# A change to a kernel

A Trainium2 kernel in raw Bass. Each change is traced through the code before it is run; then its result is given, and at the end why.

## The inputs

From the reference program:

~~~python
kernel_name = 'mk_decoder_preln_d1_seqx_r4_fb8ff1'
~~~

The reference program's inputs, by name, type and shape:

~~~text
x: float32 [64, 128, 256]
ctx_1024: float32 [64, 128, 256]
mask_BxSxS2_ik1: int32 [64, 128, 128]
L0_attn_w_q: float32 [256, 256]
L0_attn_w_k: float32 [256, 64]
L0_attn_w_v: float32 [256, 64]
L0_attn_w_o: float32 [256, 256]
L0_attn_g: float32 [256]
L0_xattn_Wq: float32 [1024, 256]
L0_xattn_bq: float32 [1024]
L0_xattn_Wk: float32 [1024, 256]
L0_xattn_bk: float32 [1024]
L0_xattn_Wv: float32 [1024, 256]
L0_xattn_bv: float32 [1024]
L0_xattn_Wo: float32 [256, 1024]
L0_xattn_bo: float32 [256]
L0_ffn_weight: float32 [256, 256]
L0_ffn_bias: float32 [256]
~~~

## The kernel

This version passes the check below. Parts that the changes do not touch are left out, as marked.

~~~python
from contextlib import ExitStack
import numpy as np
import concourse.bass as bass
from concourse import mybir
F32 = mybir.dt.float32
F32R = mybir.dt.float32r
BF16 = mybir.dt.bfloat16
I32 = mybir.dt.int32
ALU = mybir.AluOpType
ACT = mybir.ActivationFunctionType
AX_X = mybir.AxisListType.X
P = 128
B, S, D = 64, 128, 256
KC = D // P
PAIR = 2
UNITS = B // PAIR
HEADS, KV, DH = 16, 4, 16
DX = 1024
XC = DX // P
GROUPS = 4
W = PAIR * D
# ... lines 22 to 33 left out
MAGIC = 1.5 * 2.0 ** 20
# ... lines 35 to 46 stand in the diff
    def back(self, k):
        return Step(self.n - k, self.mod - k)
    def live(self):
        return not isinstance(self.n, int) or 0 <= self.n < UNITS
def at_least(eng, sem, n):
    if not isinstance(n, int) or n > 0:
        eng.wait_ge(sem, n)
# ... lines 54 to 65 left out
def decoder_layer(nc, x_d, ctx_d, mask_d, wq_d, wk_d, wv_d, wo_d, g_d, Wq_d, bq_d, Wk_d, bk_d,
                  Wv_d, bv_d, Wo_d, bo_d, fw_d, fb_d, const_d, out_d):
    with ExitStack() as stack:
        def sb(name, shape, dt=F32):
            return stack.enter_context(nc.sbuf_tensor(name, [P] + shape, dt))
        def sem(name):
            return stack.enter_context(nc.semaphore(name))
        const = sb("const", [C_END])
        ident = const[:, C_ID:C_ID + P]
        rope_q = const[:, C_RQ:C_RQ + P]
        rope_k = const[:, C_RK:C_RK + 2 * P].rearrange("p (v n) -> p v n", v=2)
        ident_bf = sb("ident_bf", [P], BF16)
# ... lines 78 to 88 stand in the diff
        u_0 = sb("u_0", [1])
# ... lines 90 to 96 stand in the diff
        x = sb("x", [4, PAIR, D])
# ... lines 98 to 100 left out
        stats = sb("stats", [3, PAIR, 6])
# ... lines 102 to 111 stand in the diff
        kS = sb("kS", [2, 2, 2, PAIR, P], F32R)
        V = sb("V", [2, PAIR, KV, 2 * DH])
        top = sb("top", [PAIR, GROUPS, 2, 2])
        topN = sb("topN", [PAIR, 2, P], BF16)
        topT = sb("topT", [PAIR, 2, P], BF16)
# ... lines 117 to 124 stand in the diff
        e_bias = sb("e_bias", [2, PAIR])
        a = sb("a", [2, PAIR, P])
# ... lines 127 to 133 stand in the diff
        inv_scale = sb("inv_scale", [PAIR * NB])
# ... lines 135 to 143 stand in the diff
        Wk = place_a[:, XC * D:].rearrange("p (j n) -> p j n", **chunks)
        Wv = place_b[:, 0:XC * D].rearrange("p (j n) -> p j n", **chunks)
        Wo = place_b[:, XC * D:].rearrange("p (j n) -> p j n", j=KC)
# ... lines 147 to 153 stand in the diff
        x1, x1b, xn2, xn3 = (place_c[:, k * 2 * W:(k + 1) * 2 * W]
                             .rearrange("p (r b n) -> p r b n", r=2, b=PAIR) for k in range(4))
# ... lines 156 to 162 stand in the diff
        y_out = [sem(f"y_out{r}") for r in range(2)]
        stacked = [sem(f"stacked{r}") for r in range(2)]
        attn_in, Wo_in, score_in, value_in, rest_in = (
# ... lines 166 to 171 stand in the diff
        rstd_done = [sem(f"rstd_done{i}") for i in range(3)]
        xn_done = [sem(f"xn_done{i}") for i in range(3)]
        v_done = sem("v_done")
        high_done = [sem("q_high_done"), sem("k_high_done")]
        low_done = [sem("q_low_done"), sem("k_low_done")]
        s1_done = [sem(f"s1_done{b}") for b in range(PAIR)]
        max_done = [sem(f"max_done{b}") for b in range(PAIR)]
        hi_done = [sem(f"hi_done{b}") for b in range(PAIR)]
        top_done = [sem(f"top_done{b}") for b in range(PAIR)]
        s2_done = [sem(f"s2_done{b}") for b in range(PAIR)]
# ... lines 182 to 188 stand in the diff
        quant = sem("quant")
        quo_done, rnd_done = sem("quo_done"), sem("rnd_done")
        xd_done = sem("xd_done")
        set_pool, set_dve = sem("set_pool"), sem("set_dve")
        set_pe, set_act = sem("set_pe"), sem("set_act")
# ... lines 194 to 197 left out
        block = stack.enter_context(nc.Block())
# ... lines 199 to 205 stand in the diff
                return w.rearrange("(c p) n -> p c n", c=c)
            def row_everywhere(v):
                return v.rearrange("(a n) -> a n", a=1).broadcast_to([P, D])
            def load_x(t):
                at_least(sp, out["wo"], t.n - 3)
                sp.dma_start(x[:, t.mod, :, :], x_u[t.n]).then_inc(x_in[t.mod], 16)
            load_x(Step(0, 0))
            sp.dma_start(const[:], const_d).then_inc(attn_in, 16)
# ... lines 214 to 221 stand in the diff
                sp.dma_start(b_cols[:, n, :], b_d.rearrange("(p j) -> p j", j=XC)).then_inc(score_in, 16)
            for w, w_d, arrived in ((Wq, Wq_d, score_in), (Wk, Wk_d, score_in), (Wv, Wv_d, value_in)):
                sp.dma_start(w[:], w_d.rearrange("(p j) n -> p j n", j=XC)).then_inc(arrived, 16)
            sp.dma_start(y_bias[:], row_everywhere(bo_d)).then_inc(rest_in, 16)
            sp.dma_start(f_bias[:], row_everywhere(fb_d)).then_inc(rest_in, 16)
            sp.dma_start(fw[:], rows(fw_d, KC)).then_inc(rest_in, 16)
            sp.dma_start(wo[:], rows(wo_d, KC)).then_inc(rest_in, 16)
# ... lines 229 to 268 left out
        def _(pe):
            mm, tr = nc.tensor.matmul, nc.tensor.transpose
            def score_side():
# ... lines 272 to 278 left out
                pe.wait_ge(set_act, 1)
                for c in range(KC):
                    for j in range(XC):
# ... lines 282 to 288 stand in the diff
                              start=(j == 0), stop=(j == XC - 1))
                for j in range(XC):
                    last = mm(ps_s[:, 1, D:D + 1], b_wide[:, 0, j, :], b_cols[:, 0, j:j + 1],
                              start=(j == 0), stop=(j == XC - 1))
                for c in range(KC):
                    for j in range(XC):
                        last = mm(ps_s[:, 1, D + 1 + c:D + 2 + c], Wk[:, j, c * P:(c + 1) * P],
# ... lines 296 to 305 stand in the diff
                                  WoT[:, j, :], start=(j == 0), stop=(j == XC - 1))
                last.then_inc(set_pe, 1)
                for j in range(XC):
                    last = mm(ps_f[:, 3, 0:D], b_wide[:, 1, j, :], WoT[:, j, :],
# ... lines 310 to 334 stand in the diff
                v = t.back(lag)
                if not v.live():
                    return
                at_least(pe, ready, count(v))
                bank_free(t, name)
                for c in range(KC):
                    for b in range(PAIR):
                        k = c * PAIR + b
                        last = tr(bank(name)[:, k * P:(k + 1) * P], src(v, b, c), ident)
                last.then_inc(done[name], 1)
            def products(t, lag, name, lhsT, w, waits):
                v = t.back(lag)
                if not v.live():
                    return
                for sm in waits:
                    at_least(pe, sm, v.n + 1)
                bank_free(t, name)
                for b in range(PAIR):
                    for c in range(KC):
# ... lines 354 to 359 stand in the diff
                    return
                r = v.mod % 2
                if b == 0:
                    pe.wait_ge(stacked[r], STACK * (v.n - r) + 2 * STACK)
# ... lines 364 to 373 left out
            def transpose_max(t, b):
                v = t.back(2)
                if not v.live():
                    return
                name = f"mT{b}"
                pe.wait_ge(top_done[b], v.n + 1)
                bank_free(t, name)
                to = bank(name)[:, 0:P].bitcast(BF16)
                for ch in range(2):
                    last = tr(to[:, ch * P:(ch + 1) * P], topN[:, b, ch, :], ident_bf[:])
                last.then_inc(done[name], 1)
            def scores(t, b):
# ... lines 386 to 390 left out
                for g in range(GROUPS):
                    for h in range(2):
                        to = ps_s[:, g, h * 256:(h + 1) * 256]
# ... lines 394 to 396 left out
            def weighted_values(t, b):
                v = t.back(2)
                if not v.live():
                    return
# ... lines 401 to 407 stand in the diff
                    last = mm(bank(name)[32 * kv:32 * kv + 32, :], V[:, v.mod % 2, b, kv, :], pr,
                              start=True, stop=True)
                last.then_inc(done[name], 1)
            def transpose_out(t, b):
# ... lines 412 to 417 left out
                for k in range(4):
                    last = tr(bank(name)[:, k * P:(k + 1) * P], O[:, b, k * P:(k + 1) * P], ident)
                last.then_inc(done[name], 1)
            def step(t):
# ... lines 422 to 457 stand in the diff
                    pe.wait_ge(out["ot0"], t.n - 2)
                transposes(t, 3, "snT", lambda v, b, c: s[:, b, c * P:(c + 1) * P],
                           out["ot1"], lambda v: v.n + 1)
                v = t.back(4)
                if v.live():
                    pe.wait_ge(out["G"], v.n + 1)
                    bank_free(t, "e")
                    for b in range(PAIR):
                        for c in range(KC):
# ... lines 467 to 479 stand in the diff
                    bank_free(t, "aT")
                    for b in range(PAIR):
                        last = tr(bank("aT")[:, b * P:(b + 1) * P], a[:, v.mod % 2, b, :], ident)
                    last.then_inc(done["aT"], 1)
                weighted_values(t, 1)
                v = t.back(4)
                if v.live():
                    pe.wait_ge(out["aT"], v.n + 1)
                    pe.wait_ge(out["U"], v.n + 1)
                    bank_free(t, "au")
                    for b in range(PAIR):
# ... lines 491 to 503 stand in the diff
            def copy(to, src):
                return nc.scalar.activation(to, src, ACT.Copy)
            def score_side():
                for g in range(GROUPS):
                    act.wait_ge(set_pe, g + 1)
# ... lines 509 to 515 stand in the diff
                v = t.back(lag)
                if v.live():
                    act.wait_ge(done[name], v.n + 1)
# ... lines 519 to 524 stand in the diff
                    act.wait_ge(done[f"mT{b}"], v.n + 1)
                    at_least(act, s2_done[b], 4 * v.n)
                    copy(topT[:, b, :, :], bank(f"mT{b}")[:, 0:P].bitcast(BF16))\
                        .then_inc(out[f"mT{b}"], 1)
            def exps(t, b):
                v = t.back(2)
                if v.live():
                    at_least(act, done[f"pv{b}"], v.n)
                    for g in range(GROUPS):
                        act.wait_ge(s2_done[b], 4 * v.n + g + 1)
                        nc.scalar.activation(prob[:, b, g, :, :, :], ps_s[:, g, :], ACT.Exp,
                                             scale=INV_SQRT_D).then_inc(exp_done[b], 1)
            def take_values(t, b):
                v = t.back(2)
                if v.live():
                    act.wait_ge(done[f"pv{b}"], v.n + 1)
                    at_least(act, done[f"ot{b}"], v.n)
                    copy(O[:, b, :], bank(f"pv{b}")).then_inc(out[f"pv{b}"], 1)
            def step(t):
# ... lines 544 to 555 stand in the diff
                    at_least(act, done["e"], v.n - 1)
                    for c in range(KC):
                        last = nc.scalar.activation(GT[:, v.mod % 2, c, :, :],
# ... lines 559 to 569 stand in the diff
                    act.wait_ge(e_bias_done, v.n + 1)
                    at_least(act, done["aT"], v.n - 1)
                    at_least(act, a_rec_done, v.n - 1)
                    for b in range(PAIR):
                        last = nc.scalar.activation(a[:, r, b, :], em[:, r, b, :], ACT.Exp,
                                                    scale=INV_SQRT_DX, bias=e_bias[:, r, b:b + 1],
# ... lines 576 to 590 stand in the diff
# ... lines 591 to 594 left out
        def _(dve):
# ... lines 596 to 614 left out
            def round_to_step(m):
# ... lines 616 to 621 stand in the diff
                    .then_inc(set_dve, 1)
                V_.tensor_copy(ident_bf[:], ident).then_inc(set_dve, 1)
                V_.tensor_copy(sel[:], const[:, C_SEL:C_END].rearrange("p (g v n) -> p g v n",
# ... lines 625 to 631 stand in the diff
                V_.tensor_copy(G_bias[:], ps_s[:, 1, D + 1:D + 1 + KC]).then_inc(set_dve, 1)
            def value_side():
# ... lines 634 to 636 left out
                for c in range(KC):
                    V_.tensor_tensor(wo[:, c, c * P:(c + 1) * P], wo[:, c, c * P:(c + 1) * P], ident,
                                     ALU.add).then_inc(set_dve, 1)
# ... lines 640 to 654 stand in the diff
# ... lines 655 to 666 left out
            def normalise(n, v, src, to):
                r = v.mod % 2
                dve.wait_ge(rstd_done[n], v.n + 1)
                for b in range(PAIR):
                    last = V_.tensor_scalar(to[:, b, :], src[:, b, :], mv[:, n, r, b, 0:1],
                                            rstd[:, n, r, b:b + 1], ALU.subtract, ALU.mult)
                last.then_inc(xn_done[n], 1)
            def maxima(t, b):
# ... lines 675 to 684 left out
                part = topN[:, b, :, :].rearrange("p c (g v two) -> p g c v two", g=GROUPS, two=2)
# ... lines 686 to 689 left out
            def divide_by_sums(t, b):
# ... lines 691 to 696 left out
                V_.reciprocal(O_rec[:, b, :].unsqueeze(2), heads[:, :, DH:DH + 1]).then_inc(rec_done, 1)
                at_least(dve, done["snT"], v.n)
                dve.wait_ge(rec_done, 2 * v.n + b + 1)
                V_.tensor_tensor(s[:, b, :].rearrange("p (h d) -> p h d", d=DH), heads[:, :, 0:DH],
                                 wide(O_rec[:, b, :].unsqueeze(2), [P, HEADS, DH]), ALU.mult)\
                    .then_inc(out[name], 1)
# ... lines 703 to 714 stand in the diff
                w = t.back(5)
# ... lines 716 to 735 stand in the diff
# ... lines 736 to 742 left out
# ... lines 743 to 748 stand in the diff
                if v.live():
                    r = v.mod % 2
                    dve.wait_ge(mask_in[r], 8 * (v.n - r) + 16)
                    V_.tensor_scalar(masked[:, r, :], mask[:, r, :], 0, None, ALU.is_equal)\
# ... lines 753 to 766 stand in the diff
# ... lines 767 to 773 left out
                if w.live():
                    q = w.mod % 2
                    dve.wait_ge(done["wo"], w.n + 1)
                    at_least(dve, x1b_done, w.n - 1)
                    V_.tensor_tensor(x1[:, q, :, :], bank("wo"), x[:, w.mod, :, :], ALU.add)\
                        .then_inc(out["wo"], 1)
# ... lines 780 to 783 left out
                if w.live():
                    dve.wait_ge(out["wo"], w.n + 1)
                    start_moments(1, x1[:, q, :, :])
                if v.live():
                    dve.wait_ge(e_max_done, v.n + 1)
                    V_.tensor_scalar(e_bias[:, r, :], e_top[:, r, :], -INV_SQRT_DX, None, ALU.mult)\
# ... lines 790 to 798 stand in the diff
                    at_least(dve, done["trx2"], v.n - 1)
                    normalise(1, v, x1[:, r, :, :], xn2[:, r, :, :])
                    dve.wait_ge(xn_done[1], v.n + 1)
# ... lines 802 to 814 stand in the diff
                    at_least(dve, x2b_done, v.n - 1)
                    for b in range(PAIR):
                        last = V_.scalar_tensor_tensor(x2[:, r, b, :], bank("au")[:, b * D:(b + 1) * D],
                                                       a_rec[:, r, b:b + 1], x1b[:, r, b, :],
                                                       ALU.mult, ALU.add)
                    last.then_inc(out["au"], 1)
                    dve.wait_ge(out["au"], v.n + 1)
# ... lines 822 to 829 left out
                    V_.tensor_tensor(y[:, r, :, :], bank("ffn"), x2b[:, r, :, :], ALU.add)\
# ... lines 831 to 833 left out
        def _(pool):
            G_ = nc.gpsimd
# ... lines 836 to 845 left out
            def to_values(m, to):
                pool.wait_ge(quant, QUANT * m + 6)
                G_.tensor_tensor(rnd[:], rnd[:], step_c[:], ALU.subtract).then_inc(rnd_done, 1)
                pool.wait_ge(rnd_done, m + 1)
                G_.tensor_tensor(blocks(to), rnd[:], wide(scale[:].unsqueeze(2), FLAT),
                                 ALU.mult).then_inc(xd_done, 1)
# ... lines 852 to 858 stand in the diff
                    r = v.mod % 2
                    pool.wait_ge(var_done[n], v.n + 1)
# ... lines 861 to 890 stand in the diff
                    r = v.mod % 2
                    at_least(pool, out["ffn"], v.n - 1)
# ... lines 893 to 896 left out
def shape_constants():
# ... lines 898 to 903 left out
    rows = np.tile(rope.T, (P // DH, 1))
# ... lines 905 to 910 left out
    for g in range(GROUPS):
        for h in range(2):
            at = C_SEL + (2 * g + h) * P
# ... lines 914 to 934 left out
~~~

## The check

Each version is built for the chip and then run in the instruction-level simulator with its race detector on. The run must end, and the outputs must be finite and agree with the reference within bounds. A version can fail by a data race, a semaphore race, a deadlock, NaN or inf, wrong values, a read of memory that it has not written, or a refusal by the build. The simulator fills memory that was never written with NaN and refuses most reads of bytes that still belong to an earlier tile.

## Change 1, to the kernel above

~~~diff
--- before.py
+++ after.py
@@ -35,12 +35,13 @@
 TIE = 2.0 ** -19
 EXPONENT = 0x7F800000
 C_ID, C_RQ, C_RK, C_SEL, C_END = 0, P, 2 * P, 4 * P, 12 * P
-FILLS = [("q", 1), ("kv", 1), ("mT0", 2), ("ot0", 3),
-         ("ot1", 3), ("G", 4), ("snT", 3), ("e", 4),
-         ("pv0", 2), ("wo", 3), ("mT1", 2), ("trc", 3),
-         ("U", 3), ("aT", 4), ("pv1", 2), ("au", 4),
-         ("trd", 5), ("trx2", 3), ("trx", 0), ("ffn", 5)]
-NAMES = [f for f, _ in FILLS]
+FILLS = [("q", 1, 0), ("kv", 1, 1), ("mT0", 2, 2), ("ot0", 3, 3), ("ot1", 3, 0),
+         ("V", 1, 2), ("G", 4, 1), ("snT", 3, 2), ("e", 4, 3), ("trc", 3, 1), ("pv0", 2, 0),
+         ("mT1", 2, 2), ("wo", 3, 3), ("trx", 0, 1), ("U", 3, 0), ("trd", 5, 2),
+         ("aT", 4, 3), ("pv1", 2, 1), ("au", 4, 2), ("trx2", 3, 0), ("ffn", 5, 3)]
+NAMES = [name for name, _, _ in FILLS]
+BANK = {name: at for name, _, at in FILLS}
+PARTED = {"snT": 0, "trd": 1, "trx2": 0, "trx": 2}
 class Step:
     def __init__(self, n, mod):
         self.n, self.mod = n, mod % 4
@@ -78,11 +79,14 @@
         sel = sb("sel", [GROUPS, 2, P], BF16)
         g_col = sb("g_col", [KC])
         wq = sb("wq", [KC, D])
-        wk = sb("wk", [KC, KV * DH])
-        wv = sb("wv", [KC, KV * DH])
+        wkv = sb("wkv", [KC, 2 * KV * DH])
         wo = sb("wo", [KC, D])
+        wq_HL = sb("wq_HL", [2, KC, D], F32R)
+        wkv_HL = sb("wkv_HL", [2, KC, 2 * KV * DH], F32R)
+        wo_HL = sb("wo_HL", [2, KC, D], F32R)
+        M_HL = sb("M_HL", [2, KC, D], F32R)
+        wdT_HL = sb("wdT_HL", [2, KC, D], F32R)
         b_cols = sb("b_cols", [3, XC])
-        M = sb("M", [KC, D])
         N = sb("N", [KC, D])
         G_bias = sb("G_bias", [KC])
         u_row = sb("u_row", [D])
@@ -90,7 +94,6 @@
         y_bias = sb("y_bias", [D])
         f_bias = sb("f_bias", [D])
         fw = sb("fw", [KC, D])
-        wdT = sb("wdT", [KC, D])
         minus_half = sb("minus_half", [PAIR])
         fill = sb("fill", [PAIR * P])
         carrier = sb("carrier", [2])
@@ -102,10 +105,11 @@
         mv = sb("mv", [3, 2, PAIR, 2])
         var = sb("var", [3, 2, PAIR])
         rstd = sb("rstd", [3, 2, PAIR])
-        xn = sb("xn", [2, PAIR, D])
-        xnT = sb("xnT", [2, KC, PAIR * P])
-        qT = sb("qT", [2, 2, PAIR, P])
-        kT = sb("kT", [2, 2, PAIR, P])
+        xn = sb("xn", [PAIR, D])
+        xnT = sb("xnT", [2, KC, PAIR * P], F32R)
+        qT = sb("qT", [2, PAIR, P])
+        kT = sb("kT", [2, PAIR, P])
+        kvT = sb("kvT", [PAIR, P])
         qHL = sb("qHL", [2, 2, 2, PAIR, P], F32R)
         kHL = sb("kHL", [2, 2, 2, PAIR, P], F32R)
         qS = sb("qS", [2, GROUPS, 2, PAIR, P], F32R)
@@ -117,8 +121,9 @@
         O = sb("O", [PAIR, 4 * P])
         O_rec = sb("O_rec", [PAIR, HEADS])
         s = sb("s", [PAIR, D])
-        sT = sb("sT", [2, KC, PAIR, P])
+        sT = sb("sT", [2, KC, PAIR, P], F32R)
         u_prod = sb("u_prod", [PAIR, D])
+        u_sum = sb("u_sum", [PAIR])
         u = sb("u", [2, PAIR])
         em = sb("em", [2, PAIR, P])
         e_top = sb("e_top", [2, PAIR])
@@ -127,7 +132,7 @@
         a_sum = sb("a_sum", [2, PAIR])
         a_rec = sb("a_rec", [2, PAIR])
         aT = sb("aT", [2, PAIR, P])
-        x2 = sb("x2", [2, PAIR, D])
+        xn2T = sb("xn2T", [2, KC, PAIR * P], F32R)
         x2b = sb("x2b", [2, PAIR, D])
         amax = sb("amax", [PAIR * NB])
         scale = sb("scale", [PAIR * NB])
@@ -135,9 +140,10 @@
         quo = sb("quo", [PAIR * NB, BLOCK])
         step_c = sb("step_c", [PAIR * NB, BLOCK])
         rnd = sb("rnd", [PAIR * NB, BLOCK])
-        xd = sb("xd", [2, PAIR, D])
-        xdT = sb("xdT", [2, KC, PAIR, P])
+        xd = sb("xd", [PAIR, D])
+        xdT = sb("xdT", [2, KC, PAIR, P], F32R)
         y = sb("y", [2, PAIR, D])
+        staged = sb("staged", [3, W])
         place_a, place_b, place_c = (sb(f"place_{n}", [4 * W * 2]) for n in "abc")
         chunks = dict(j=XC, n=D)
         Wq = place_a[:, 0:XC * D].rearrange("p (j n) -> p j n", **chunks)
@@ -147,7 +153,7 @@
         WoT = place_c[:, 0:XC * D].rearrange("p (j n) -> p j n", **chunks)
         b_wide = place_c[:, XC * D:].rearrange("p (v j n) -> p v j n", v=2, j=XC)
         prob = place_a[:, :].rearrange("p (b g v c q) -> p b g v c q", b=PAIR, g=GROUPS, v=2, c=2)
-        xn2T = place_b[:, 0:2 * W].rearrange("p (r c n) -> p r c n", r=2, c=KC)
+        x2 = place_b[:, 0:2 * W].rearrange("p (r b n) -> p r b n", r=2, b=PAIR)
         GT, ctxT = (place_b[:, k * 2 * W:(k + 1) * 2 * W]
                     .rearrange("p (r c b n) -> p r c b n", r=2, c=KC, b=PAIR) for k in (1, 2))
         U = place_b[:, 6 * W:].rearrange("p (r b n) -> p r b n", r=2, b=PAIR)
@@ -156,7 +162,7 @@
         ps_s = stack.enter_context(nc.psum_tensor("ps_s", [P, GROUPS, 512], F32))
         ps_f = stack.enter_context(nc.psum_tensor("ps_f", [P, 4, 512], F32))
         def bank(name):
-            return ps_f[:, NAMES.index(name) % 4, :]
+            return ps_f[:, BANK[name], :]
         x_in = [sem(f"x_in{r}") for r in range(4)]
         cx_in = [sem(f"cx_in{r}") for r in range(2)]
         mask_in = [sem(f"mask_in{r}") for r in range(2)]
@@ -166,6 +172,7 @@
             sem(f"{n}_in") for n in ("attn", "Wo", "score", "value", "rest"))
         done = {f: sem(f"{f}_done") for f in NAMES}
         out = {f: sem(f"{f}_out") for f in NAMES}
+        low = {f: sem(f"{f}_low") for f in PARTED}
         st_done = [sem(f"st_done{i}") for i in range(3)]
         mv_done = [sem(f"mv_done{i}") for i in range(3)]
         var_done = [sem(f"var_done{i}") for i in range(3)]
@@ -182,7 +189,7 @@
         exp_done = [sem(f"exp_done{b}") for b in range(PAIR)]
         rec_done = sem("rec_done")
         x1b_done, x2b_done = sem("x1b_done"), sem("x2b_done")
-        u_done = sem("u_done")
+        u_sum_done, u_done = sem("u_sum_done"), sem("u_done")
         masked_done, where_done = sem("masked_done"), sem("where_done")
         e_max_done, e_bias_done = sem("e_max_done"), sem("e_bias_done")
         a_done, a_rec_done = sem("a_done"), sem("a_rec_done")
@@ -199,7 +206,7 @@
         K_ROWS = slice(0, KV * DH)
         STACK = 24 * 16 // 2
         QUANT = 6
-        SET_DVE = 12
+        SET_DVE = 19
         @block.sync
         def _(sp):
             def rows(w, c):
@@ -214,8 +221,9 @@
             sp.dma_start(g_col[:], g_d.rearrange("(c p) -> p c", p=P),
                          allow_slow_non_contiguous=True).then_inc(attn_in, 16)
             sp.dma_start(wq[:], rows(wq_d, KC)).then_inc(attn_in, 16)
-            sp.dma_start(wk[:], rows(wk_d, KC)).then_inc(attn_in, 16)
-            sp.dma_start(wv[:], rows(wv_d, KC)).then_inc(attn_in, 16)
+            for n, w_d in enumerate((wk_d, wv_d)):
+                sp.dma_start(wkv[:, :, n * KV * DH:(n + 1) * KV * DH], rows(w_d, KC))\
+                    .then_inc(attn_in, 16)
             load_x(Step(1, 1))
             sp.dma_start(Wo[:], rows(Wo_d, KC)).then_inc(Wo_in, 16)
             for n, b_d in enumerate((bq_d, bk_d, bv_d)):
@@ -282,7 +290,7 @@
                         last = mm(ps_s[:, 0, c * D:(c + 1) * D], Wq[:, j, c * P:(c + 1) * P],
                                   Wk[:, j, :], start=(j == 0), stop=(j == XC - 1))
                 last.then_inc(set_pe, 1)
-                pe.wait_ge(set_dve, 4)
+                pe.wait_ge(set_dve, 7)
                 pe.wait_ge(set_act, 2)
                 for j in range(XC):
                     last = mm(ps_s[:, 1, 0:D], b_wide[:, 0, j, :], Wq[:, j, :],
@@ -296,10 +304,10 @@
                                   b_cols[:, 0, j:j + 1], start=(j == 0), stop=(j == XC - 1))
                 last.then_inc(set_pe, 1)
                 pe.wait_ge(set_act, 4)
-                pe.wait_ge(set_dve, 8)
+                pe.wait_ge(set_dve, 12)
             def value_side():
                 pe.wait_ge(value_in, 16)
-                pe.wait_ge(out["kv"], 2)
+                pe.wait_ge(out["pv1"], 1)
                 for c in range(KC):
                     for j in range(XC):
                         last = mm(ps_f[:, 1, c * D:(c + 1) * D], Wv[:, j, c * P:(c + 1) * P],
@@ -310,25 +318,25 @@
                               start=(j == 0), stop=(j == XC - 1))
                 last.then_inc(set_pe, 1)
                 pe.wait_ge(xd_done, 1)
-                pe.wait_ge(set_dve, SET_DVE)
+                pe.wait_ge(set_dve, SET_DVE - 1)
                 for c in range(KC):
                     for o in range(KC):
                         last = tr(ps_f[:, 3, c * D + o * P:c * D + (o + 1) * P],
-                                  xd[:, 1, o, c * P:(c + 1) * P], ident)
+                                  xd[:, o, c * P:(c + 1) * P], ident)
                 last.then_inc(set_pe, 1)
-                pe.wait_ge(set_act, 5)
+                pe.wait_ge(set_dve, SET_DVE)
             pe.wait_ge(attn_in, 16 * 5)
-            pe.wait_ge(set_dve, 3)
+            pe.wait_ge(set_dve, 6)
             def bank_free(t, name):
                 n = NAMES.index(name)
                 while True:
-                    n -= 4
+                    n -= 1
                     if n < 0:
                         n, t = n + len(FILLS), t.back(1)
                     if isinstance(t.n, int) and t.n < 0:
                         return
-                    before, lag = FILLS[n]
-                    if t.back(lag).live():
+                    before, lag, at = FILLS[n]
+                    if at == BANK[name] and t.back(lag).live():
                         at_least(pe, out[before], t.n - lag + 1)
                         return
             def transposes(t, lag, name, src, ready, count, dtype=F32):
@@ -354,6 +362,11 @@
                         last = mm(bank(name)[:, b * D:(b + 1) * D], lhsT(v, b, c), w[:, c, :],
                                   start=(c == 0), stop=(c == KC - 1))
                 last.then_inc(done[name], 1)
+            def product_of_parts(to, lhsT, rhs):
+                terms = [(i, j, c) for c in range(KC) for i, j in ((0, 0), (0, 1), (1, 0))]
+                for n, (i, j, c) in enumerate(terms):
+                    last = mm(to, lhsT(i, c), rhs(j, c), start=(n == 0), stop=(n == len(terms) - 1))
+                return last
             def scores_for_max(t, b):
                 v = t.back(2)
                 if not v.live():
@@ -401,7 +414,7 @@
                 name = f"pv{b}"
                 pe.wait_ge(exp_done[b], 4 * v.n + 4)
                 if b == 0:
-                    pe.wait_ge(v_done, v.n + 1)
+                    pe.wait_ge(out["V"], v.n + 1)
                 bank_free(t, name)
                 for kv in range(KV):
                     pr = prob[:, b, kv // 2::2, kv % 2, :, :].rearrange("p g c q -> p c g q")
@@ -422,36 +435,35 @@
                 scores_for_max(t, 0)
                 v = t.back(1)
                 if v.live():
-                    r = v.mod % 2
-                    pe.wait_ge(out["trx"], v.n + 1)
+                    pe.wait_ge(low["trx"], v.n + 1)
                     bank_free(t, "q")
                     for ch in range(2):
-                        for c in range(KC):
-                            last = mm(bank("q")[:, ch * 256:(ch + 1) * 256], wq[:, c, ch * P:(ch + 1) * P],
-                                      xnT[:, r, c, :], start=(c == 0), stop=(c == KC - 1))
+                        last = product_of_parts(bank("q")[:, ch * 256:(ch + 1) * 256],
+                                                lambda i, c: wq_HL[:, i, c, ch * P:(ch + 1) * P],
+                                                lambda j, c: xnT[:, j, c, :])
                     last.then_inc(done["q"], 1)
                     bank_free(t, "kv")
-                    for b in range(PAIR):
-                        for c in range(KC):
-                            mm(bank("kv")[:, 256 + 64 * b:320 + 64 * b],
-                               xnT[:, r, c, b * P:(b + 1) * P], wv[:, c, :],
-                               start=(c == 0), stop=(c == KC - 1))
-                    for c in range(KC):
-                        last = mm(bank("kv")[0:KV * DH, 0:256], wk[:, c, :], xnT[:, r, c, :],
-                                  start=(c == 0), stop=(c == KC - 1))
-                    last.then_inc(done["kv"], 1)
+                    product_of_parts(bank("kv")[:, 0:256], lambda i, c: wkv_HL[:, i, c, :],
+                                     lambda j, c: xnT[:, j, c, :]).then_inc(done["kv"], 1)
                 transpose_max(t, 0)
                 transpose_out(t, 0)
                 transpose_out(t, 1)
                 scores(t, 0)
-                v = t.back(4)
-                if v.live():
-                    pe.wait_ge(out["trx2"], v.n + 1)
+                v = t.back(1)
+                if v.live():
+                    pe.wait_ge(v_done, v.n + 1)
+                    bank_free(t, "V")
+                    for b in range(PAIR):
+                        last = tr(bank("V")[:, b * P:(b + 1) * P], kvT[:, b, :], ident)
+                    last.then_inc(done["V"], 1)
+                v = t.back(4)
+                if v.live():
+                    pe.wait_ge(low["trx2"], v.n + 1)
                     bank_free(t, "G")
                     for c in range(KC):
-                        for k in range(KC):
-                            last = mm(bank("G")[:, c * 256:(c + 1) * 256], M[:, k, c * P:(c + 1) * P],
-                                      xn2T[:, v.mod % 2, k, :], start=(k == 0), stop=(k == KC - 1))
+                        last = product_of_parts(bank("G")[:, c * 256:(c + 1) * 256],
+                                                lambda i, k: M_HL[:, i, k, c * P:(c + 1) * P],
+                                                lambda j, k: xn2T[:, j, k, :])
                     last.then_inc(done["G"], 1)
                 scores_for_max(t, 1)
                 if t.back(3).live():
@@ -467,13 +479,25 @@
                             last = mm(bank("e")[:, b * P:(b + 1) * P], GT[:, v.mod % 2, c, b, :],
                                       ctxT[:, v.mod % 2, c, b, :], start=(c == 0), stop=(c == KC - 1))
                     last.then_inc(done["e"], 1)
-                weighted_values(t, 0)
-                products(t, 3, "wo", lambda v, b, c: sT[:, v.mod % 2, c, b, :], wo, [out["snT"]])
-                transpose_max(t, 1)
                 transposes(t, 3, "trc", lambda v, b, c: cx[:, v.mod % 2, b, c * P:(c + 1) * P],
                            cx_in[t.back(3).mod % 2], lambda v: 8 * (v.n - v.mod % 2) + 16)
+                weighted_values(t, 0)
+                transpose_max(t, 1)
                 scores(t, 1)
+                v = t.back(3)
+                if v.live():
+                    pe.wait_ge(low["snT"], v.n + 1)
+                    bank_free(t, "wo")
+                    for b in range(PAIR):
+                        last = product_of_parts(bank("wo")[:, b * D:(b + 1) * D],
+                                                lambda i, c: sT[:, i, c, b, :],
+                                                lambda j, c: wo_HL[:, j, c, :])
+                    last.then_inc(done["wo"], 1)
+                transposes(t, 0, "trx", lambda v, b, c: xn[:, b, c * P:(c + 1) * P],
+                           xn_done[0], lambda v: v.n + 1)
                 products(t, 3, "U", lambda v, b, c: ctxT[:, v.mod % 2, c, b, :], N, [out["trc"]])
+                transposes(t, 5, "trd", lambda v, b, c: xd[:, b, c * P:(c + 1) * P],
+                           xd_done, lambda v: v.n + 2)
                 v = t.back(4)
                 if v.live():
                     pe.wait_ge(a_done, v.n + 1)
@@ -491,13 +515,17 @@
                         last = mm(bank("au")[:, b * D:(b + 1) * D], aT[:, v.mod % 2, b, :],
                                   U[:, v.mod % 2, b, :], start=True, stop=True)
                     last.then_inc(done["au"], 1)
-                transposes(t, 5, "trd", lambda v, b, c: xd[:, v.mod % 2, b, c * P:(c + 1) * P],
-                           xd_done, lambda v: v.n + 2)
                 transposes(t, 3, "trx2", lambda v, b, c: xn2[:, v.mod % 2, b, c * P:(c + 1) * P],
                            xn_done[1], lambda v: v.n + 1)
-                transposes(t, 0, "trx", lambda v, b, c: xn[:, v.mod % 2, b, c * P:(c + 1) * P],
-                           xn_done[0], lambda v: v.n + 1)
-                products(t, 5, "ffn", lambda v, b, c: xdT[:, v.mod % 2, c, b, :], wdT, [out["trd"]])
+                v = t.back(5)
+                if v.live():
+                    pe.wait_ge(low["trd"], v.n + 1)
+                    bank_free(t, "ffn")
+                    for b in range(PAIR):
+                        last = product_of_parts(bank("ffn")[:, b * D:(b + 1) * D],
+                                                lambda i, c: xdT[:, i, c, b, :],
+                                                lambda j, c: wdT_HL[:, j, c, :])
+                    last.then_inc(done["ffn"], 1)
             steps(pe, step, score_side, value_side)
         @block.scalar
         def _(act):
@@ -509,7 +537,7 @@
                     copy(WoT[:, 2 * g:2 * g + 2, :], ps_s[:, g, :]).then_inc(set_act, 1)
             def value_side():
                 act.wait_ge(set_pe, 9)
-                copy(wdT[:], ps_f[:, 3, :]).then_inc(set_act, 1)
+                copy(wdT_HL[:, 0, :, :], ps_f[:, 3, :]).then_inc(set_act, 1)
                 act.wait_ge(set_dve, SET_DVE)
             act.wait_ge(set_pool, 5)
             def take(t, lag, name, to, free):
@@ -519,6 +547,20 @@
                     for sm in free:
                         at_least(act, sm, v.n - 1)
                     copy(to(v.mod % 2), bank(name)).then_inc(out[name], 1)
+            def take_parts(t, lag, name, to, reader):
+                v = t.back(lag)
+                if v.live():
+                    slot = PARTED[name]
+                    act.wait_ge(done[name], v.n + 1)
+                    at_least(act, done[reader], v.n)
+                    copy(to, bank(name))
+                    if name == "snT":
+                        at_least(act, low["trx2"], v.n)
+                    elif name == "trx2":
+                        act.wait_ge(low["snT"], v.n + 1)
+                    else:
+                        at_least(act, low[name], v.n)
+                    copy(staged[:, slot, :], bank(name)).then_inc(out[name], 1)
             def take_max(t, b):
                 v = t.back(2)
                 if v.live():
@@ -544,12 +586,24 @@
                 v = t.back(1)
                 if v.live():
                     act.wait_ge(done["kv"], v.n + 1)
+                    at_least(act, done["V"], v.n)
+                    copy(kvT[:], bank("kv")[:, 0:256]).then_inc(v_done, 1)
+                take_max(t, 0)
+                if v.live():
+                    r = v.mod % 2
+                    at_least(act, stacked[r], STACK * (v.n - r))
+                    act.wait_ge(out["q"], v.n + 1)
+                    copy(qHL[:, r, 0, :, :, :], qT[:]).then_inc(high_done[0], 1)
+                    act.wait_ge(out["kv"], v.n + 1)
+                    copy(kHL[K_ROWS, r, 0, :, :, :], kT[K_ROWS]).then_inc(high_done[1], 1)
+                exps(t, 0)
+                if v.live():
+                    act.wait_ge(done["V"], v.n + 1)
                     at_least(act, done["pv1"], v.n - 1)
                     copy(V[:, v.mod % 2, :, :, 0:DH],
-                         bank("kv")[:, 256:384].rearrange("p (b k d) -> p b k d", b=PAIR, k=KV))\
-                        .then_inc(v_done, 1)
-                take_max(t, 0)
-                exps(t, 0)
+                         bank("V")[:, 0:256].rearrange("p (b v k d) -> p b v k d", b=PAIR, v=2,
+                                                       k=KV)[:, :, 1, :, :])\
+                        .then_inc(out["V"], 1)
                 v = t.back(4)
                 if v.live():
                     act.wait_ge(done["G"], v.n + 1)
@@ -559,11 +613,22 @@
                                                     bank("G")[:, c * 256:(c + 1) * 256],
                                                     ACT.Identity, bias=G_bias[:, c:c + 1])
                     last.then_inc(out["G"], 1)
-                take(t, 3, "snT", lambda r: sT[:, r, :, :, :], [done["wo"]])
+                take_parts(t, 3, "snT", sT[:, 0, :, :, :], "wo")
+                v = t.back(4)
+                if v.live():
+                    r = v.mod % 2
+                    act.wait_ge(done["e"], v.n + 1)
+                    act.wait_ge(u_done, v.n + 1)
+                    at_least(act, a_done, v.n - 1)
+                    for b in range(PAIR):
+                        last = nc.scalar.activation(em[:, r, b, :], bank("e")[:, b * P:(b + 1) * P],
+                                                    ACT.Identity, bias=u[:, r, b:b + 1])
+                    last.then_inc(out["e"], 1)
+                take(t, 3, "trc", lambda r: ctxT[:, r, :, :, :], [done["e"], done["U"]])
                 take_values(t, 0)
                 take_max(t, 1)
-                take(t, 3, "trc", lambda r: ctxT[:, r, :, :, :], [done["e"], done["U"]])
                 exps(t, 1)
+                take_parts(t, 0, "trx", xnT[:, 0, :, :], "kv")
                 v = t.back(4)
                 if v.live():
                     r = v.mod % 2
@@ -576,15 +641,14 @@
                                                     accum_out=a_sum[:, r, b:b + 1])
                     last.then_inc(a_done, 1)
                 take(t, 3, "U", lambda r: U[:, r, :, :], [done["au"]])
+                take_parts(t, 5, "trd", xdT[:, 0, :, :, :], "ffn")
                 v = t.back(4)
                 if v.live():
                     act.wait_ge(done["aT"], v.n + 1)
                     at_least(act, done["au"], v.n - 1)
                     copy(aT[:, v.mod % 2, :, :], bank("aT")[:, 0:256]).then_inc(out["aT"], 1)
                 take_values(t, 1)
-                take(t, 5, "trd", lambda r: xdT[:, r, :, :, :], [done["ffn"]])
-                take(t, 3, "trx2", lambda r: xn2T[:, r, :, :], [done["G"]])
-                take(t, 0, "trx", lambda r: xnT[:, r, :, :], [done["kv"]])
+                take_parts(t, 3, "trx2", xn2T[:, 0, :, :], "G")
             steps(act, step, score_side, value_side)
         def wide(ap, shape):
             return ap.broadcast_to(shape)
@@ -616,6 +680,11 @@
                 dve.wait_ge(quant, QUANT * m + 5)
                 V_.scalar_tensor_tensor(rnd[:], quo[:], -TIE, step_c[:], ALU.add, ALU.add)\
                     .then_inc(quant, 1)
+            def split(w_, parts, n):
+                V_.tensor_copy(parts[:, 0, :, :], w_).then_inc(set_dve, 1)
+                dve.wait_ge(set_dve, n)
+                V_.tensor_tensor(parts[:, 1, :, :], w_, parts[:, 0, :, :].bitcast(F32), ALU.subtract)\
+                    .then_inc(set_dve, 1)
             def score_side():
                 dve.wait_ge(score_in, 16 * 5)
                 V_.tensor_copy(b_wide[:], wide(b_cols[:, 1:3, :].unsqueeze(3), [P, 2, XC, P]))\
@@ -625,7 +694,7 @@
                                                                        g=GROUPS, v=2))\
                     .then_inc(set_dve, 1)
                 dve.wait_ge(set_pe, 5)
-                V_.tensor_copy(M[:], ps_s[:, 0, :]).then_inc(set_dve, 1)
+                split(ps_s[:, 0, :].rearrange("p (c n) -> p c n", c=KC), M_HL, 10)
                 dve.wait_ge(set_pe, 6)
                 V_.tensor_copy(u_row[:], ps_s[:, 1, 0:D])
                 V_.tensor_copy(u_0[:], ps_s[:, 1, D:D + 1])
@@ -640,15 +709,24 @@
                 power_below(0)
                 grid_step(0)
                 round_to_step(0)
+                dve.wait_ge(set_dve, 14)
+                split(wo[:], wo_HL, 15)
                 dve.wait_ge(set_pe, 7)
                 V_.tensor_copy(N[:], ps_f[:, 1, :]).then_inc(set_dve, 1)
                 dve.wait_ge(set_pe, 8)
                 V_.tensor_tensor(y_bias[:], ps_f[:, 3, 0:D], y_bias[:], ALU.add).then_inc(set_dve, 1)
+                dve.wait_ge(set_act, 5)
+                V_.tensor_tensor(wdT_HL[:, 1, :, :],
+                                 ps_f[:, 3, :].rearrange("p (c n) -> p c n", c=KC),
+                                 wdT_HL[:, 0, :, :].bitcast(F32), ALU.subtract).then_inc(set_dve, 1)
                 dve.wait_ge(set_dve, SET_DVE)
             dve.wait_ge(attn_in, 16 * 5)
-            for w_ in (wq, wv, wk):
+            for w_ in (wq, wkv):
                 V_.tensor_tensor(w_[:], w_[:], wide(g_col[:].unsqueeze(2), [P, KC, w_.shape[2]]),
                                  ALU.mult).then_inc(set_dve, 1)
+            dve.wait_ge(set_dve, 2)
+            split(wq[:], wq_HL, 3)
+            split(wkv[:], wkv_HL, 5)
             dve.wait_ge(set_pool, 5)
             def carry_wait():
                 V_.tensor_copy(carrier[:, 0:1], carrier[:, 1:2])
@@ -703,12 +781,10 @@
             def step(t):
                 maxima(t, 0)
                 v = t.back(1)
-                r = v.mod % 2
-                if v.live():
-                    at_least(dve, stacked[r], STACK * (v.n - r))
-                    at_least(dve, low_done[0], v.n - 1)
+                if v.live():
+                    at_least(dve, low_done[0], v.n)
                     dve.wait_ge(done["q"], v.n + 1)
-                    V_.tensor_tensor(qT[:, r, :, :, :].rearrange("p c b n -> p (c b) n"),
+                    V_.tensor_tensor(qT[:].rearrange("p c b n -> p (c b) n"),
                                      bank("q").rearrange("p (k n) -> p k n", n=P),
                                      wide(rope_q.unsqueeze(1), [P, 4, P]), ALU.mult)\
                         .then_inc(out["q"], 1)
@@ -716,20 +792,14 @@
                 if w.live():
                     normalise(2, w, x2[:, w.mod % 2, :, :], xn3[:, w.mod % 2, :, :])
                 if v.live():
-                    dve.wait_ge(out["q"], v.n + 1)
-                    V_.tensor_copy(qHL[:, r, 0, :, :, :], qT[:, r, :, :, :]).then_inc(high_done[0], 1)
-                    at_least(dve, low_done[1], v.n - 1)
+                    at_least(dve, low_done[1], v.n)
                     dve.wait_ge(v_done, v.n + 1)
-                    V_.tensor_tensor(kT[K_ROWS, r, :, :, :],
+                    V_.tensor_tensor(kT[K_ROWS],
                                      wide(bank("kv")[K_ROWS, 0:256].rearrange("p (b n) -> p b n", b=PAIR)
                                           .unsqueeze(1), [KV * DH, 2, PAIR, P]),
                                      wide(rope_k[K_ROWS].unsqueeze(2), [KV * DH, 2, PAIR, P]), ALU.mult)\
                         .then_inc(out["kv"], 1)
                 divide_by_sums(t, 0)
-                if v.live():
-                    dve.wait_ge(out["kv"], v.n + 1)
-                    V_.tensor_copy(kHL[K_ROWS, r, 0, :, :, :], kT[K_ROWS, r, :, :, :])\
-                        .then_inc(high_done[1], 1)
                 divide_by_sums(t, 1)
                 if w.live():
                     dve.wait_ge(xn_done[2], w.n + 1)
@@ -743,6 +813,9 @@
                 if t.live():
                     finish_moments(0, t, 1.0 + RMS_EPS, LN_EPS * RMS_EPS)
                 maxima(t, 1)
+                if t.live():
+                    at_least(dve, done["trx"], t.n)
+                    normalise(0, t, x[:, t.mod, :, :], xn[:])
                 if w.live():
                     power_below(w.n + 1)
                 v = t.back(4)
@@ -753,14 +826,6 @@
                         .then_inc(masked_done, 1)
                 if w.live():
                     grid_step(w.n + 1)
-                if v.live():
-                    dve.wait_ge(done["e"], v.n + 1)
-                    dve.wait_ge(u_done, v.n + 1)
-                    at_least(dve, a_done, v.n - 1)
-                    for b in range(PAIR):
-                        last = V_.tensor_scalar(em[:, r, b, :], bank("e")[:, b * P:(b + 1) * P],
-                                                u[:, r, b:b + 1], u_0[:, 0:1], ALU.add, ALU.add)
-                    last.then_inc(out["e"], 1)
                 if w.live():
                     round_to_step(w.n + 1)
                 if v.live():
@@ -790,9 +855,6 @@
                         .then_inc(e_bias_done, 1)
                 if w.live():
                     finish_moments(1, w, 1.0, LN_EPS)
-                if t.live():
-                    at_least(dve, done["trx"], t.n - 1)
-                    normalise(0, t, x[:, t.mod, :, :], xn[:, t.mod % 2, :, :])
                 v = t.back(3)
                 if v.live():
                     r = v.mod % 2
@@ -802,13 +864,20 @@
                     for b in range(PAIR):
                         last = V_.scalar_tensor_tensor(u_prod[:, b, :], xn2[:, r, b, :], 1.0, u_row[:],
                                                        ALU.mult, ALU.mult,
-                                                       accum_out=u[:, r, b:b + 1])
-                    last.then_inc(u_done, 1)
+                                                       accum_out=u_sum[:, b:b + 1])
+                    last.then_inc(u_sum_done, 1)
                 v = t.back(4)
                 if v.live():
                     r = v.mod % 2
                     dve.wait_ge(a_done, v.n + 1)
                     V_.reciprocal(a_rec[:, r, :], a_sum[:, r, :]).then_inc(a_rec_done, 1)
+                v = t.back(3)
+                if v.live():
+                    dve.wait_ge(u_sum_done, v.n + 1)
+                    V_.tensor_scalar(u[:, v.mod % 2, :], u_sum[:], u_0[:, 0:1], None, ALU.add)\
+                        .then_inc(u_done, 1)
+                v = t.back(4)
+                if v.live():
                     dve.wait_ge(done["au"], v.n + 1)
                     dve.wait_ge(a_rec_done, v.n + 1)
                     dve.wait_ge(x1b_done, v.n + 1)
@@ -852,7 +921,7 @@
             def value_side():
                 pool.wait_ge(rest_in, 16 * 4)
                 to_quotients(0, fw[:])
-                to_values(0, xd[:, 1, :, :])
+                to_values(0, xd[:])
                 pool.wait_ge(set_dve, SET_DVE)
             def root(n, v):
                 if v.live():
@@ -861,30 +930,46 @@
                     at_least(pool, xn_done[n], v.n - 1)
                     G_.tensor_tensor(rstd[:, n, r, :], var[:, n, r, :], minus_half[:], ALU.pow)\
                         .then_inc(rstd_done[n], 1)
+            def take_low(t, lag, name, parts):
+                v = t.back(lag)
+                if v.live():
+                    pool.wait_ge(out[name], v.n + 1)
+                    G_.tensor_tensor(parts[1], staged[:, PARTED[name], :], parts[0].bitcast(F32),
+                                     ALU.subtract).then_inc(low[name], 1)
+            def by_part(ap, pattern):
+                return [ap[:, part].rearrange(pattern) for part in range(2)]
+            xnT_parts = by_part(xnT, "p c n -> p (c n)")
+            sT_parts = by_part(sT, "p c b n -> p (c b n)")
+            xn2T_parts = by_part(xn2T, "p c n -> p (c n)")
+            xdT_parts = by_part(xdT, "p c b n -> p (c b n)")
             def step(t):
                 v = t.back(1)
                 if v.live():
                     r = v.mod % 2
                     for n, (full, parts, rows) in enumerate(((qT, qHL, slice(0, P)), (kT, kHL, K_ROWS))):
                         pool.wait_ge(high_done[n], v.n + 1)
-                        G_.tensor_tensor(parts[rows, r, 1, :, :, :], full[rows, r, :, :, :],
+                        G_.tensor_tensor(parts[rows, r, 1, :, :, :], full[rows],
                                          parts[rows, r, 0, :, :, :].bitcast(F32), ALU.subtract)\
                             .then_inc(low_done[n], 1)
                 v = t.back(5)
                 if v.live():
                     to_quotients(v.n + 1, xn3[:, v.mod % 2, :, :])
                 root(0, t)
-                if v.live():
-                    at_least(pool, done["trd"], v.n - 1)
-                    to_values(v.n + 1, xd[:, v.mod % 2, :, :])
+                take_low(t, 3, "snT", sT_parts)
+                if v.live():
+                    at_least(pool, done["trd"], v.n)
+                    to_values(v.n + 1, xd[:])
                 v = t.back(3)
                 root(1, v)
+                take_low(t, 0, "trx", xnT_parts)
                 if v.live():
                     r = v.mod % 2
                     at_least(pool, out["au"], v.n - 1)
                     G_.tensor_tensor(x1b[:, r, :, :], x1[:, r, :, :],
                                      wide(y_bias[:].unsqueeze(1), [P, PAIR, D]), ALU.add)\
                         .then_inc(x1b_done, 1)
+                take_low(t, 5, "trd", xdT_parts)
+                take_low(t, 3, "trx2", xn2T_parts)
                 v = t.back(4)
                 root(2, v)
                 if v.live():
~~~

### Trace

1. Hunks in order.
- FILLS gains "V" and a bank per fill; NAMES, BANK and PARTED follow.
- SBUF: wk/wv become wkv. F32R pairs wq_HL, wkv_HL, wo_HL, M_HL and wdT_HL appear. xn, qT, kT and xd become single; xnT, sT, xn2T and xdT become high/low pairs. kvT, u_sum and staged are new. x2 moves to place_b.
- Semaphores: `low`, `u_sum_done`; SET_DVE is 19.
- PE: new set_dve thresholds, bank_free by bank, product_of_parts, a V transpose, earlier trx and trd.
- ACT: take_parts, kvT, high copies of q and k, em.
- DVE: split, earlier normalise(0), u through u_sum.
- Pool: take_low.

2. set_dve count. The scaling loop gives 2. `split(wq[:], wq_HL, 3)` gives 3 and 4, and `split(wkv[:], wkv_HL, 5)` gives 5 and 6, so PE's `pe.wait_ge(set_dve, 6)` fits. In score_side, b_wide is 7, ident_bf 8, sel 9, the M split 10 and 11, G_bias 12; PE waits 7 and 12. In value_side the two wo adds are 13 and 14, its split 15 and 16, N 17, y_bias 18, the wdT low part 19. Every constant agrees.

3. Banks. Bank 0: q, ot1, pv0, U, trx2. Bank 1: kv, G, trc, trx, pv1. Bank 2: mT0, V, snT, mT1, trd, au. Bank 3: ot0, e, wo, aT, ffn. PE's step issues q, kv, mT0, ot0, ot1, V, G, snT, e, trc, pv0, mT1, wo, trx, U, trd, aT, pv1, au, trx2, ffn, exactly FILLS. bank_free walks back to the last live fill with `at == BANK[name]`. For q at t=4 it wraps to trx2 at step 3, lag 3: `out["trx2"]` at least 1, correct. kv has two readers, but DVE's kT waits `v_done` from ACT's copy before it increments `out["kv"]`, so one count covers both.

4. Setup banks. The old wait for two kv fills places value_side after step 2. There bank 1 was last filled by pv1 of unit 0, and `pe.wait_ge(out["pv1"], 1)` covers it. Bank 3 has no live fill before step 3. The xd transposes refill bank 3 after set_dve 18, after y_bias was read. DVE reads that bank after `set_act` 5, hence after ACT's copy, and PE proceeds at 19.

5. Can Pool overwrite single-buffered xd while setup still reads it? At unit 0 `at_least(pool, done["trd"], v.n)` is empty. Pool's value_side ends on `pool.wait_ge(set_dve, SET_DVE)`, reached through set_pe 9, so those transposes have ended. At unit 20, done["trd"] ≥ 20 covers units 0–19.

6. High/low pairs. At step t ACT waits `done["kv"]` ≥ t before rewriting xnT's high part; that is all kv products through unit t−1, and q precedes kv on PE. The Trainium skill's tensor page says matmuls start and complete in program order. Pool writes the low part after `out["trx"]`, and PE waits `low["trx"]`. sT, xn2T and xdT have wo, G and ffn as readers likewise. The first ACT copy carries no increment; the PSUM page states strict FIFO for ScalarE, so the second copy's increment serves for both.

7. staged slot 0 is shared. snT of unit n waits `low["trx2"]` ≥ n, units up to n−1. trx2 of unit n waits `low["snT"]` ≥ n+1. The users alternate and each overwrite follows Pool's read. Slots 1 and 2 wait on their own low count.

8. Does the order cycle? Pool: root(0), low snT, to_values, root(1), low trx, x1b, low trd, low trx2, root(2). DVE's normalise(0) now precedes power_below, and root(0) stands behind to_quotients. to_quotients' waits are left out; rnd needs quo first and quo_done exists, which fits quotients that do not need power_below. PE wo needs low snT, which needs ACT's snT, PE's snT, and DVE's out["ot1"]: all earlier. ACT's e needs u_done of unit t−4, made at step t−1. trx follows wo on PE, and ACT takes it after exps(1), whose scores precede wo. trd needs to_values, which needs DVE's round; no printed DVE wait before that needs a later PE fill. aT needs out["wo"], which DVE issues after round. No cycle appears.

9. q and k. DVE rewrites qT after `low_done[0]` ≥ n, which Pool raises after ACT's high copy, so both readers are done. The removed stacked wait reappears in ACT before qHL and kHL: unit 4 waits 192·4 = 768, two earlier even units at 384. kT is the same.

10. V. The wkv product puts K in rows 0–63 and V in 64–127. Transposed columns split as (b v k d) = 2·2·4·16 = 256, and index 1 selects V. kvT waits `done["V"]` ≥ n; pv0 waits `out["V"]`.

11. em moves to ACT with bias u, now including u_0: u_sum_done orders that add. DVE's read of em lies in left-out lines; they stood behind DVE's own `out["e"]` increment, so whether they wait on it cannot be read. em slot reuse is held by `a_done` ≥ n−1.

12. r survives: au's r is set in the a_rec block, and the u block between does not assign it.

13. Overlays. x2 takes place_b words 0–1023, over Wv; it is first written at step 4, after DVE waited set_pe 7. GT, ctxT and U stay put.

14. Legality. Both operands of each split product are F32R, subtraction reads the high part through bitcast(F32), and Pool touches only SBUF. Each product closes its accumulation group before the next starts in that bank. Three terms omit only low·low, a tiny error.

15. Space. Changes in words: weights +3584, xn −512, qT and kT −1024, kvT +256, u_sum +2, xd −512, staged +1536; xn2T and x2 exchange. That is +3330 words, 13,320 bytes. Printed tensors total about 50,960 words besides three hidden lines and NB. Taking cx, mask and masked as 1024, 512 and 512 words, and some 48 for the NB tensors, gives about 53,050 words, 212,200 bytes, against about 208 KiB. That is close, and the hidden dtypes decide it; no overflow is shown.

16. Weighing. No fault follows from the printed lines. The riskiest new access is staged slot 0, closed by `act.wait_ge(low["snT"], v.n + 1)` and its mirror. Remaining doubts are the space total and hidden waits on out["e"]. The forecast is that it passes.

Verdict before the run: it passes the check (chance of passing: 75 in 100).

### Result

The version passed the check.

## Why change 1 passed

A near version failed with a data race:

~~~text
PsumBankConflict: PSUM bank conflict (core 0): Activation READ(ps_f) and the earlier PE WRITE(ps_f) both use PSUM bank 5, partitions 0-31, and nothing orders them: the earlier instruction is PE instruction #177 and engine Activation is only synchronized with PE instructions through #176.
Prior Instruction I-823 :  PE Matmult wait:S[trx_out]>=3 out=[dt.float32@ps_f_set+512:[[2048, 128], [1, 256]]] in=[dt.float32@place_c_set:[[4096, 128], [1, 256]], dt.float32@place_b_set:[[4096, 128], [1, 128]]] start_tensor_calc=True stop_tensor_calc=False tile_size=(128, 128) tile_position=(0, 0) 
[cut]
~~~

From that version to this one:

~~~diff
--- before.py
+++ after.py
@@ -308,5 +308,5 @@
             def value_side():
                 pe.wait_ge(value_in, 16)
-                pe.wait_ge(out["trx"], 3)
+                pe.wait_ge(out["pv1"], 1)
                 for c in range(KC):
                     for j in range(XC):
~~~

The place most easily broken is bank 1 of `ps_f`, which `value_side` fills without calling `bank_free`; only its handwritten wait orders it.

In step 2 PE issues kv, trx and then pv1 of unit 0 into bank 1. G and trc are not yet live, so pv1 is the last fill. ACT's `take_values(t, 1)` copies it out and increments `out["pv1"]`, so `pe.wait_ge(out["pv1"], 1)` holds the N product until that read has ended.

The near version waited `out["trx"]` at 3. ACT raises that in step 2 before `take_values(t, 1)`, so PE could start N while pv1 was still being read. The message fits: a PE write with `wait:S[trx_out]>=3` to `ps_f_set+512`, operands in place_b and place_c (Wv, WoT), bank 5, which is `ps_f` bank 1 behind the four banks of `ps_s`. ACT was synchronized only through PE #176, likely pv1's last matmul, while N is #177. The ACT read is not named; pv1's copy is likely.

The rule comes from the message and the PSUM page: two engines on one bank and quadrant must be ordered. The page says the chip reports an error rather than stalling.

The trace in hindsight. The forecast was right. Step 4 decided it: "bank 1 was last filled by pv1 of unit 0" is exactly what the near version's wait missed. Step 16 named staged slot 0 as riskiest instead; slot 0 is closed by the line quoted there together with its mirror, `at_least(act, low["trx2"], v.n)`.

Steps resting on unseen lines or inference: step 4 placed `value_side` after step 2 from the old wait, since `steps` is left out; step 8 guessed that to_quotients needs no power_below; step 6 went from strict FIFO, a queue order, to one increment serving two copies. Steps 11 and 15 left open the reads of em and the SBUF total. Recounted, the printed tensors come to about 50,955 words; the build and run settle both for the check.

To carry over. When fills are reordered among PSUM banks, recheck each handwritten wait outside the general bank check: it must cover every reader of the last fill issued before it in that bank.
